# A change to a kernel

A Trainium2 kernel in raw Bass. Each change is traced through the code before it is run; then its result is given, and at the end why.

## The inputs

From the reference program:

~~~python
kernel_name = 'mk_conv_seq_d2_conv_nchw256_r2_6fe9de'
~~~

The reference program's inputs, by name, type and shape:

~~~text
x: float32 [8, 128, 32, 32]
L0_conv_norm_w: float32 [128]
L0_conv_norm_b: float32 [128]
L0_conv_wq: float32 [128, 128]
L0_conv_bq: float32 [128]
L0_conv_wk: float32 [128, 128]
L0_conv_bk: float32 [128]
L0_conv_wv: float32 [128, 128]
L0_conv_bv: float32 [128]
L0_conv_wp: float32 [128, 128]
L0_conv_bp: float32 [128]
L1_conv_w1: float32 [49, 32]
L1_conv_b1: float32 [32]
L1_conv_w2: float32 [32, 3]
L1_conv_b2: float32 [3]
L1_conv_wr: float32 [128, 128]
~~~

## The kernel

This version passes the check below. Parts that the changes do not touch are left out, as marked.

~~~python
from contextlib import ExitStack
import numpy as np
import concourse.bass as bass
from concourse import mybir
F32 = mybir.dt.float32
F32R = mybir.dt.float32r
ALU = mybir.AluOpType
ACT = mybir.ActivationFunctionType
AX = mybir.AxisListType
B, C, SIDE = 8, 128, 32
N = SIDE * SIDE
P = 128
HALF = 512
TILES = N // P
# ... lines 15 to 17 left out
TAPS = 7
NK = TAPS * TAPS
KEPS = 1e-8
NZ = 7
CH = 16 * NZ
NF = (NK + 1) // 2
UA = 2 * CH + 2 * NF
UB = 4 * NZ
UR = UA + TILES * UB
UO = CH
def ana_cols(t):
    def pair(k):
        return 2 * UA + UB * (2 * k + 1)
    own = min(t, TILES - 1 - t)
# ... lines 32 to 37 left out
UW = sum(2 * UA + UB * (2 * k + 1) for k in range(TILES // 2))
# ... lines 39 to 41 left out
T_END = T_COS + N
K_MID, K_LO, K_ROWS = 32, 64, 96
# ... lines 44 to 50 left out
ML_P2, ML_P = 0, 1
ML_ABS, ML_BIG = 3, 5
ML_TINY, ML_RB = 6, 7
ML_S, ML_A = 8, 10
ML_SQ, ML_N2, ML_NR = 12, 14, 15
ML_M, ML_D = 16, 17
# ... lines 57 to 59 left out
ML_UV = 25
ML_LAM, ML_L2 = 27, 28
ML_E, ML_K, ML_RS = 29, 30, 31
# ... lines 63 to 68 stand in the diff
    def rounded(v):
        bits = v.view(np.uint32)
# ... lines 71 to 74 left out
def shape_tables():
# ... lines 76 to 86 left out
        for row in range(SIDE):
# ... lines 88 to 93 left out
    centre = taps[:NF]
    for t in range(TILES):
        start, _, at = ana_cols(t)
        over = start + UO - at
        own = start + UA + UB * t if t < TILES // 2 else start
        for hl in range(4):
            hh = 4 * t + hl
            for w in range(SIDE):
                row = hl * SIDE + w
# ... lines 103 to 107 left out
    syn = np.zeros((P, T_END))
# ... lines 109 to 128 left out
    gam = np.zeros((K_ROWS, GAM + NK * NK))
# ... lines 130 to 134 left out
    for row in range(CH):
# ... lines 136 to 151 left out
    syn = np.concatenate([syn_hi[:, near], syn_lo[:, near], syn_hi[:, far], syn_lo[:, far]], 1)
# ... lines 153 to 155 left out
def attention_filter_kernel(nc, x, norm_w, norm_b, wq, bq, wk, bk, wv, bv, wp, bp, w1, b1, w2, b2,
# ... lines 157 to 159 left out
    with ExitStack() as ctx:
        def sb(name, shape, dt=F32):
            return ctx.enter_context(nc.sbuf_tensor(name, shape, dt))
# ... lines 163 to 166 left out
        def over(*groups):
            held = []
            for names in groups[:-1]:
                with ExitStack() as phase:
# ... lines 171 to 189 stand in the diff
             ("RTH", [P, 4 * P], F32R), ("RTL", [P, 4 * P], F32R),
             ("VTH", [P, 4 * P], F32R), ("VTL", [P, 4 * P], F32R),
# ... lines 192 to 215 left out
        MINUS_HALF, ONE = sb("MINUS_HALF", [P, 1]), sb("ONE", [P, 1])
        PLUS_HALF = sb("PLUS_HALF", [P, 1])
        UNUSED = sb("UNUSED", [P, 1])
        NMX, RS, RI = sb("NMX", [P, 2]), sb("RS", [P, 4]), sb("RI", [P, 4])
        W1, B1, W2 = sb("W1", [NK, HID]), sb("B1", [HID, 1]), sb("W2", [HID, 3])
        B2 = sb("B2", [NK, 3])
        C25, W1S, HIDV = sb("C25", [NF, B]), sb("W1S", [NF, HID]), sb("HIDV", [HID, B])
        ML = sb("ML", [NK, ML_END, B])
# ... lines 224 to 229 left out
        QI, KI, VI, RI_ = 0, 1, 2, 3
        def s_bank(t):
# ... lines 232 to 251 stand in the diff
        s = {n: sem(n) for n in names}
        block = ctx.enter_context(nc.Block())
# ... lines 254 to 271 left out
        def _(sp):
            sp.dma_start(MISC[:], misc).then_inc(s["d_misc"], 16)
            for i, w in ((0, wq), (1, wk), (4, wr)):
                sp.dma_start(WRAW[:, i, :], w).then_inc(s["d_w"], 16)
            sp.wait_ge(s["d_vec"], 16 * 6)
            sp.dma_start(W1[:], w1).then_inc(s["d_mlp"], 16)
            sp.dma_start(B1[:], b1.rearrange("(c a) -> c a", a=1)).then_inc(s["d_mlp"], 16)
            sp.dma_start(W2[:], w2).then_inc(s["d_mlp"], 16)
            sp.dma_start(B2[:], b2.rearrange("(a c) -> a c", a=1).broadcast_to([NK, 3]))\
                .then_inc(s["d_mlp"], 16)
# ... lines 282 to 291 stand in the diff
                    .then_inc(s["d_out"], 16)
            for h in range(2):
                half = slice(h * HALF, (h + 1) * HALF)
                sp.wait_ge(s["v_o"], 2 * (B - 1) + h + 1)
                sp.dma_start(out_v[:, B - 1, half], X[:, (B - 1) * N + h * HALF:][:, 0:HALF])\
                    .then_inc(s["d_out"], 16)
            sp.wait_ge(s["d_out"], 16 * (B + 1))
        @block.tensor
        def _(pe):
            def mm(o, a, b_, start, stop):
                return pe.matmul(o, a, b_, start=start, stop=stop)
            pe.wait_ge(s["d_misc"], 16)
# ... lines 304 to 383 left out
            def out_project(p, h, nxt):
# ... lines 385 to 403 left out
            def features(t, o):
                start, width, at = ana_cols(t)
                cols = slice(start, start + width)
                for n, (a, r) in enumerate(passes(XTH[:, t, :], XTL[:, t, :],
                                                  ANH[:, cols], ANL[:, cols])):
                    ins = pe.matmul(o[:, at:at + width], a, r, start=t == FIRST and n == 0,
                                    stop=t == LAST and n == 2, skip_group_check=True)
                return ins
            def analysis(p):
                pe.wait_ge(s["v_xl"], 2 * p + 2)
                pe.wait_ge(s["d_ana"], 32)
# ... lines 415 to 417 left out
            def rt(n):
                pe.wait_ge(s["g_rst"], 2 * n + 2)
                if n > 0:
                    pe.wait_ge(s["v_rtl"], n)
                else:
                    pe.wait_ge(s["v_lo"], 2 * TILES * B)
                for i, c in enumerate((1, 2, 3, 0)):
                    ins = pe.transpose(bank(4)[0:CH, i * P:(i + 1) * P],
                                       RST[:, c * CH:(c + 1) * CH], eye)
                ins.then_inc(s["p_rt"], 1)
            def r3(n):
# ... lines 429 to 435 stand in the diff
                    d_ = slice((2 + c) * P, (3 + c) * P)
                    for a, r in passes(SPH[0:CH, w], SPL[0:CH, w], RTH[0:CH, d_], RTL[0:CH, d_]):
                        ins = mm(bank(5)[:, 0:P], a, r, m == 0, m == 5)
                        m += 1
                ins.then_inc(s["p_r3"], 1)
            def v3(n):
# ... lines 442 to 450 stand in the diff
                    if i >= 2:
                        if i == 2:
                            pe.wait_ge(s["v_v3l"], n + 1)
                        w = slice(2 * P + (i - 2) * CH, 2 * P + (i - 1) * CH)
# ... lines 455 to 461 stand in the diff
                    pe.wait_ge(s["a_kbh"], n + 1)
                if n > 0:
                    pe.wait_ge(s["a_kh2"], 2 * n + h - 1)
                else:
                    pe.wait_ge(s["a_exp"], TILES * B)
                mm(bank(2 + h), KB[0:K_ROWS, :], COS[0:K_ROWS, h * HALF:(h + 1) * HALF],
                   True, True).then_inc(s["p_kh"], 1)
            def z(b, h):
                pe.wait_ge(s["v_vtl"], b + 1)
                pe.wait_ge(s["d_far"], 16)
                if b == 0 and h == 1:
                    pe.wait_ge(s["a_ur"], B + 1)
# ... lines 474 to 488 left out
            def mix(b, h, last=False):
                if last:
# ... lines 491 to 502 stand in the diff
                b0, b1 = BATCHES[g]
                for b in range(b0, b1):
                    ins = mm(o[0:NF, C25_AT + b - b0:C25_AT + b - b0 + 1],
                             R[:, b * UR + UO + 2 * CH + NF:b * UR + UO + UA],
                             MISC[:, M_MEAN:M_MEAN + 1], True, True)
                ins.then_inc(s["p_c25"], 1)
            def hidden(g, o):
                b0, b1 = BATCHES[g]
                pe.wait_ge(s["v_c25"], g + 1)
                mm(o[0:HID, HID_AT:HID_AT + b1 - b0], W1S[:], C25[:, b0:b1], True, True)\
                    .then_inc(s["p_hid"], 1)
            def parameters(g, o):
                b0, b1 = BATCHES[g]
                pe.wait_ge(s["v_hid"], g + 1)
                for j in range(3):
                    at = PAR_AT + j * (b1 - b0)
                    ins = mm(o[0:NK, at:at + b1 - b0], W2[:, j:j + 1].broadcast_to([HID, NK]),
                             HIDV[:, b0:b1], True, True)
                ins.then_inc(s["p_par"], 1)
            def kernel_sum(g, o):
                b0, b1 = BATCHES[g]
                pe.wait_ge(s["a_ex"], g + 1)
                mm(o[0:NK, SUM_AT:SUM_AT + b1 - b0], MISC[0:NK, M_ONES:M_ONES + NK],
                   ML[:, ML_K, b0:b1], True, True).then_inc(s["p_sum"], 1)
            def kernel_thirds(g, o):
                b0, b1 = BATCHES[g]
                pe.wait_ge(s["v_k"], g + 1)
                for n, w in enumerate((M_SEL, M_SELT)):
                    at = K3_AT + n * (b1 - b0)
                    ins = mm(o[0:K_ROWS, at:at + b1 - b0], MISC[0:NK, w:w + K_ROWS],
                             K[:, b0:b1], True, True)
                ins.then_inc(s["p_k3"], 1)
# ... lines 535 to 557 stand in the diff
                    pe.wait_ge(s["v_wl"], 1)
                    project(0, QI, "p_q", 0)
                    project(0, KI, "p_k", N)
                for t in range(TILES):
                    if prev and t == 0:
                        values(p, 0, 2)
                    if t >= 2:
                        pe.wait_ge(s["a_exp"], TILES * b + t - 1)
# ... lines 566 to 570 left out
                    if prev:
                        if t == 1:
# ... lines 573 to 576 left out
                            if not nxt:
                                parameters(0, bank(MISC_BANK))
# ... lines 579 to 585 stand in the diff
                            x1_transposes(p, 0)
                        if t == 4:
                            values(p, 1, 2)
                    else:
                        if t == 3:
                            pe.wait_ge(s["d_mlp"], 16 * 4)
# ... lines 592 to 594 left out
                    if t == 4:
                        if prev:
                            pe.wait_ge(s["v_xl"], 2 * p + 1)
# ... lines 598 to 615 left out
                if nxt:
                    pe.wait_ge(s["a_exp"], TILES * b + TILES - 1)
                    project(b + 1, QI, "p_q", 0)
                    pe.wait_ge(s["a_exp"], TILES * b + TILES)
                    project(b + 1, KI, "p_k", N)
                else:
                    pe.wait_ge(s["a_exp"], TILES * b + TILES - 1)
# ... lines 623 to 625 left out
                if not nxt:
# ... lines 627 to 700 stand in the diff
            act.dma_start(X[:, 0:N], x_v[0]).then_inc(s["d_x0"], 16)
            for i, w in ((3, wp), (2, wv)):
                act.dma_start(WRAW[:, i, :], w).then_inc(s["d_w2"], 16)
            for i, v in enumerate((norm_w, norm_b, bq, bk, bv, bp)):
                act.dma_start(VEC[:, i:i + 1], v.rearrange("(c a) -> c a", a=1))\
                    .then_inc(s["d_vec"], 16)
            act.wait_ge(s["g_one"], 2)
            act.wait_ge(s["g_zero"], 1)
            act.activation(UNUSED[:], ONE[:], ACT.Exp).then_inc(s["a_ur"], 1)
# ... lines 710 to 724 left out
            def out_hi(p, h, pv=PV_BANK):
                act.wait_ge(s["p_pv"], 2 * p + h + 1)
                act.activation(HNH[:, h * HALF:(h + 1) * HALF], bank(pv), ACT.Identity,
                               scale=GAO[:, 0:1]).then_inc(s["a_oh"], 1)
# ... lines 729 to 751 left out
            def misc_hi(dst, done, n, out_sem):
                act.wait_ge(s[done], n)
                act.activation(dst, bank(MISC_BANK).rearrange("p (j n) -> p j n", j=4), ACT.Copy)\
                    .then_inc(s[out_sem], 1)
# ... lines 756 to 761 left out
            def g_hi(n):
                act.wait_ge(s["v_gf"], n + 1)
                if n > 0:
                    act.wait_ge(s["p_vt"], n)
                act.activation(GH[0:CH, :], GF[0:CH, :], ACT.Copy).then_inc(s["a_gh"], 1)
            def g3_copy(n):
# ... lines 768 to 775 left out
            def khat_copy(n, h):
                act.wait_ge(s["p_kh"], 2 * n + h + 1)
                if n > 0:
                    act.wait_ge(s["g_kx"], 2 * n + h - 1)
                act.activation(KHAT[:, h * HALF:(h + 1) * HALF], bank(2 + h), ACT.Copy)\
                    .then_inc(s["a_kh2"], 1)
# ... lines 782 to 784 left out
            def z_hi(b, h):
                d_ = slice(h * HALF, (h + 1) * HALF)
                copy(ZH[:, d_], ZF[:, d_], "v_z", 2 * b + h + 1, "a_zh")
            def rt_hi(n):
                copy(RTH[0:CH, :], bank(4, HALF, CH), "p_rt", n + 1, "a_rth")
# ... lines 790 to 795 left out
            def magnitudes(g):
                b0, b1 = BATCHES[g]
# ... lines 798 to 808 stand in the diff
                b0, b1 = BATCHES[g]
                act.wait_ge(s["v_ex"], g + 1)
                act.activation(ML[:, ML_K, b0:b1], ML[:, ML_E, b0:b1], ACT.Exp, scale=-1.0)\
                    .then_inc(s["a_ex"], 1)
            def k3_hi(g, o):
                b0, b1 = BATCHES[g]
                act.wait_ge(s["p_k3"], g + 1)
                act.activation(K3[:].rearrange("p (g b) -> p g b", g=2)[:, :, b0:b1],
                               o[0:K_ROWS, K3_AT:K3_AT + 2 * (b1 - b0)]
                               .rearrange("p (g b) -> p g b", g=2), ACT.Copy)\
                    .then_inc(s["a_k3"], 1)
            def features_copy(p, bank_):
                act.wait_ge(s["p_u"], p + 1)
                act.activation(R[:, bass.ds(p * UR, UR)], bank(bank_, UR), ACT.Copy)\
                    .then_inc(s["a_ur"], 1)
# ... lines 824 to 863 left out
            def tail(p):
                et_hi(p, 7)
                out_hi(p, 0)
                k_hi(0)
# ... lines 868 to 919 stand in the diff
            TT, TS, STT = dve.tensor_tensor, dve.tensor_scalar, dve.scalar_tensor_tensor
# ... lines 921 to 959 left out
            mb = bank(MISC_BANK)
# ... lines 961 to 1002 left out
            def et_lo(b, t):
# ... lines 1004 to 1006 left out
                for k in range(2):
                    dve.wait_ge(s["a_hi"], 2 * (TILES * b + t) + k + 1)
                    part = (slice(None), h, slice(4 * k, 4 * k + 4), slice(i * P, (i + 1) * P))
                    TT(etl[part], bank(ET_BANK + k).rearrange("p (j n) -> p j n", j=4),
                       eth[part].bitcast(F32), ALU.subtract).then_inc(s["v_lo"], 1)
            def misc_lo(lo, hi, done, n, out_sem):
                dve.wait_ge(s[done], n)
                TT(lo, bank(MISC_BANK).rearrange("p (j n) -> p j n", j=4), hi.bitcast(F32),
                   ALU.subtract).then_inc(s[out_sem], 1)
# ... lines 1016 to 1021 left out
            def residual(p, h):
                dve.wait_ge(s["p_op"], 2 * p + h + 1)
                dve.wait_ge(s["v_bv"], p + 1)
                dve.wait_ge(s["g_x1"], 2 * p + 1)
                STT(out=T[:, h * HALF:(h + 1) * HALF], in0=bank(MISC_BANK),
                    scalar=BV[:, bass.ds(p, 1)], in1=X[:, bass.ds(p * N + h * HALF, HALF)],
                    op0=ALU.add, op1=ALU.add).then_inc(s["v_x1"], 1)
# ... lines 1029 to 1031 left out
            def g_full(n):
# ... lines 1033 to 1040 left out
            def g_lo(n):
                dve.wait_ge(s["v_gf"], n + 1)
                lo(GL[0:CH, :], GF[0:CH, :], GH[0:CH, :], "a_gh", n + 1, "v_gl")
            def rt_lo(n):
                lo(RTL[0:CH, :], bank(4, HALF, CH), RTH[0:CH, :], "a_rth", n + 1, "v_rtl")
# ... lines 1046 to 1049 left out
            def z_sum(b, h):
                d_ = slice(h * HALF, (h + 1) * HALF)
                dve.wait_ge(s["p_z"], 2 * b + h + 1)
                dve.wait_ge(s["g_kx"], 2 * b + h + 1)
                if b > 0:
                    dve.wait_ge(s["g_zl"], 2 * b + h - 1)
                TT(ZF[:, d_], bank(h), KX[:, d_], ALU.add).then_inc(s["v_z"], 1)
            def z_lo_last(h):
                d_ = slice(h * HALF, (h + 1) * HALF)
                lo(ZL[:, d_], ZF[:, d_], ZH[:, d_], "a_zh", 2 * (B - 1) + h + 1, "v_zl")
# ... lines 1060 to 1066 stand in the diff
                dve.wait_ge(s["a_ur"], b1 + 1)
                TT(fr, fr, fr, ALU.mult).then_inc(s["v_m2"], 1)
                dve.wait_ge(s["v_m2"], 2 * g + 1)
                TT(fr[:, :, 0:NF], fr[:, :, 0:NF], fr[:, :, NF:2 * NF], ALU.add)\
                    .then_inc(s["v_m2"], 1)
            def centre_copy(g, o):
                b0, b1 = BATCHES[g]
                dve.wait_ge(s["p_c25"], g + 1)
                dve.tensor_copy(C25[:, b0:b1], o[0:NF, C25_AT:C25_AT + b1 - b0])\
                    .then_inc(s["v_c25"], 1)
            def hidden_relu(g, o):
                b0, b1 = BATCHES[g]
                dve.wait_ge(s["p_hid"], g + 1)
                TS(HIDV[:, b0:b1], o[0:HID, HID_AT:HID_AT + b1 - b0], B1[:, 0:1], 0.0,
                   ALU.add, ALU.max).then_inc(s["v_hid"], 1)
            ml = [0]
            def small(ins):
                ml[0] += 1
                ins.then_inc(s["v_ml"], 1)
            def settle():
                dve.wait_ge(s["v_ml"], ml[0])
            def params(g, o):
                b0, b1 = BATCHES[g]
# ... lines 1090 to 1104 stand in the diff
                if part == 1:
                    small(STT(out=m(ML_ABS, 2), in0=m(ML_P, 2), scalar=-1.0, in1=m(ML_P, 2),
# ... lines 1107 to 1113 left out
                    small(dve.reciprocal(m(ML_RB), m(ML_RB)))
                    settle()
# ... lines 1116 to 1135 stand in the diff
                    settle()
                    small(TT(m(ML_SC, 2), m(ML_GE, 2), wide(ML_D, 2), ALU.mult))
# ... lines 1138 to 1142 left out
                    small(TT(m(ML_SC), m(ML_SC), m(ML_SGN), ALU.mult))
                    settle()
# ... lines 1145 to 1151 stand in the diff
                    small(STT(out=m(ML_UV + 1), in0=m(ML_SC), scalar=y_, in1=m(ML_UV + 1),
                              op0=ALU.mult, op1=ALU.add))
# ... lines 1154 to 1159 left out
                elif part == 5:
                    small(dve.reciprocal(m(ML_LAM, 2), m(ML_LAM, 2)))
                    small(TT(m(ML_UV, 2), m(ML_UV, 2), wide(ML_RN, 2), ALU.mult))
# ... lines 1163 to 1172 stand in the diff
                small(dve.reciprocal(rs, rs))
                settle()
                TT(K[:, b0:b1], ML[:, ML_K, b0:b1], rs, ALU.mult).then_inc(s["v_k"], 1)
            def k3_lo(g, o):
                b0, b1 = BATCHES[g]
                k3 = K3[K_LO:K_ROWS, :].rearrange("p (g b) -> p g b", g=2)[:, :, b0:b1]
                lo(k3, o[K_LO:K_ROWS, K3_AT:K3_AT + 2 * (b1 - b0)]
                   .rearrange("p (g b) -> p g b", g=2), k3, "a_k3", g + 1, "v_k3")
            def g_columns(g, o):
                b0, b1 = BATCHES[g]
                nb = b1 - b0
                dve.wait_ge(s["p_g1"], g + 1)
                for k in range(2):
                    dve.tensor_copy(GC.rearrange("p (b c) -> p c b", b=B)
                                    [:, k * 2 * NZ:(k + 1) * 2 * NZ, b0:b1],
                                    o[0:CH, G_AT:G_AT + 4 * NZ * nb]
                                    .rearrange("p (c b) -> p c b", b=2 * nb)
                                    [:, :, k * nb:(k + 1) * nb]).then_inc(s["v_g1"], 1)
            def g3_columns(g, o):
                b0, b1 = BATCHES[g]
                nb = b1 - b0
                at = G_AT + 4 * NZ * nb
                dve.wait_ge(s["p_g3"], g + 1)
                dve.tensor_copy(G3C[0:NK, :].rearrange("p (b c) -> p c b", b=B)[:, :, b0:b1],
                                o[0:NK, at:at + NK * nb].rearrange("p (c b) -> p c b", b=nb))\
                    .then_inc(s["v_g3"], 1)
            def image(b, cur, prev, nxt):
                p = b - 1
                mb = bank(MISC_BANK)
                if not nxt:
                    magnitudes_squared(0)
                if not prev:
# ... lines 1205 to 1223 stand in the diff
                        misc_lo(XTL[:, 0:4, :], XTH[:, 0:4, :], "a_xh", 2 * p + 1, "v_xl")
                    if t == 6:
# ... lines 1226 to 1233 left out
                    if not nxt and t == 1:
                        hidden_relu(0, mb)
                    if prev and t == 1:
# ... lines 1237 to 1242 stand in the diff
                    if nxt and t == 5:
                        group_norm_b(b + 1, MISC_BANK)
# ... lines 1245 to 1275 left out
            def tail(p):
                u = bank(LAST_U_BANK)
# ... lines 1278 to 1305 stand in the diff
                if i == 1:
                    hidden_relu(1, o)
                if i == 3:
                    kernel_norm(1, o)
# ... lines 1310 to 1326 stand in the diff
                    kernel_chain(1, 4)
                if i == 3:
# ... lines 1329 to 1331 left out
                if i == 1:
# ... lines 1333 to 1343 stand in the diff
            pool.memset(MINUS_HALF[:], -0.5).then_inc(s["g_one"], 1)
            pool.memset(ONE[:], 1.0).then_inc(s["g_one"], 1)
            pool.memset(PLUS_HALF[:], 0.5).then_inc(s["g_one"], 1)
            pool.memset(UNUSED[:], 0.0).then_inc(s["g_zero"], 1)
            pool.memset(GAO[:], 1.0).then_inc(s["g_x1"], 1)
            pool.wait_ge(s["g_one"], 1)
            def rstd(n):
                pool.wait_ge(s["v_gn"], 6 * n + 3)
                TT(GD[:], GS[:], MINUS_HALF[:], ALU.pow).then_inc(s["g_gn"], 1)
# ... lines 1353 to 1368 left out
            def keep_x1(p, h):
                pool.wait_ge(s["v_x1"], 2 * p + h + 1)
                pool.tensor_copy(X[:, bass.ds(p * N + h * HALF, HALF)],
                                 T[:, h * HALF:(h + 1) * HALF]).then_inc(s["g_x1"], 1)
# ... lines 1373 to 1388 left out
            def angle_root(g):
                b0, b1 = BATCHES[g]
                pool.wait_ge(s["g_one"], 3)
                pool.wait_ge(s["v_n2"], g + 1)
                TT(ML[:, ML_NR, b0:b1], ML[:, ML_N2, b0:b1],
                   PLUS_HALF[0:NK, :].broadcast_to([NK, b1 - b0]), ALU.pow)\
                    .then_inc(s["g_nr"], 1)
# ... lines 1396 to 1400 left out
            def image(b, cur, prev, nxt):
                p = b - 1
                for t in range(TILES):
# ... lines 1404 to 1411 left out
                    if nxt and t == 5:
                        rstd(b + 1)
# ... lines 1414 to 1446 stand in the diff
                if more > 2:
# ... lines 1448 to 1469 left out
~~~

## The check

Each version is built for the chip and then run in the instruction-level simulator with its race detector on. The run must end, and the outputs must be finite and agree with the reference within bounds. A version can fail by a data race, a semaphore race, a deadlock, NaN or inf, wrong values, a read of memory that it has not written, or a refusal by the build. The simulator fills memory that was never written with NaN and refuses most reads of bytes that still belong to an earlier tile. The race detector takes semaphore waits and drains, with what follows from them, as order. Queue order serves between TensorE's matmuls and transposes, except in the row-tile case below; on another engine it does not order a compute instruction's write after an earlier compute instruction's read, whatever the distance. It also counts as data races, when nothing orders them, two engines on one PSUM bank and 32-partition quadrant, reads included; two matmuls from different row tiles of one tiling mode into one bank and quadrant; and two Pool instructions in which different Q7 cores both read or both write the same 16 partitions, the cores being counted from each operand's start partition. A wait on an engine's compute instruction covers its earlier compute instructions. Most reads of SBUF or PSUM bytes last written under another tensor's name are refused, padding included.

## Change 1, to the kernel above

~~~diff
--- before.py
+++ after.py
@@ -63,6 +63,7 @@
 ML_END = 32
 GAM = 2 * NZ * CH
 BATCHES = ((0, B - 2), (B - 2, B))
+SMALL = 35
 S_U = 2 * (2 * P + 2 * CH)
 S_END = S_U + 4 * HALF
 def parts(a):
@@ -171,19 +172,22 @@
                     held += [phase.enter_context(nc.sbuf_tensor(*n)) for n in names]
             return held + [sb(*n) for n in groups[-1]]
         XTF, COS = over([("XTF", [P, N], F32)], [("COS", [P, N], F32R)])
+        ANHF, ANLF, ANH, ANL = over([("ANHF", [P, UW], F32), ("ANLF", [P, UW], F32)],
+                                    [("ANH", [P, UW], F32R), ("ANL", [P, UW], F32R)])
         HNH, HNL = sb("HNH", [P, N], F32R), sb("HNL", [P, N], F32R)
         VH, VL = sb("VH", [P, TILES, P], F32R), sb("VL", [P, TILES, P], F32R)
         XTH, XTL = sb("XTH", [P, TILES, P], F32R), sb("XTL", [P, TILES, P], F32R)
         R = sb("R", [P, B * UR])
-        ANH, ANL = sb("ANH", [P, UW], F32R), sb("ANL", [P, UW], F32R)
         MISC = sb("MISC", [P, M_END])
-        (E, QH, QL, KH, KL, ETH, ETL,
+        (E, QH, QL, KH, KL, ETH, ETL, SYF, _, GAMF,
          SY, RST, GC, R3S, G3S, _, GAMT, _,
          RTH, RTL, VTH, VTL, GH, GL, V3, KB, GF, G3C, _,
          ZH, ZL, ZF, _, KHAT, KX, _) = over(
             [("E", [P, 4 * N], F32), ("QH", [P, N], F32R), ("QL", [P, N], F32R),
              ("KH", [P, N], F32R), ("KL", [P, N], F32R),
              ("ETH", [P, 2 * TILES * HALF], F32R), ("ETL", [P, 2 * TILES * HALF], F32R)],
+            [("SYF", [P, S_END], F32), ("GAP", [P, 4 * N - S_END], F32),
+             ("GAMF", [P, GAM + NK * NK], F32)],
             [("SY", [P, S_END], F32R), ("RST", [P, 4 * P], F32), ("GC", [P, B * 4 * NZ], F32),
              ("R3S", [P, P], F32), ("G3S", [P, P], F32), ("GAP0", [P, 96], F32),
              ("GAMT", [P, GAM + NK * NK + 7], F32R), ("GAP1", [P, 120], F32),
@@ -232,20 +236,21 @@
             return PS[:, (t % 2) * N:(t % 2 + 1) * N]
         def bank(i, n=HALF, parts=P):
             return PS[0:parts, i * HALF:i * HALF + n]
-        ET_BANK, PV_BANK, MISC_BANK = 4, 6, 7
+        ET_BANK, PV_BANK, MISC_BANK, NET_BANK = 4, 6, 7, 7
         C25_AT, HID_AT, PAR_AT, SUM_AT, K3_AT, G_AT = 0, 16, 32, 64, 96, 0
         GN1_AT, GN2_AT, GN3_AT, W1S_AT = 256, 288, 304, 320
         LAST_PV_BANK, LAST_U_BANK = 0, 1
-        MIX_BANK = (5, 7)
+        def mix_bank(b, h):
+            return bank(7 if b == B - 1 and h == 1 else 5)
         names = """
-            d_x0 d_xs d_xt d_w d_w2 d_vec d_misc d_ana d_cos d_near d_far d_mlp d_gam d_out
+            d_x0 d_xs d_xt d_w d_w2 d_vec d_misc d_ana d_cos d_near d_far d_mlp d_gam d_gam3 d_out
             g_one g_zero p_wt v_wpt v_wt p_bvp v_bvp v_bqs a_wh v_wl p_w1s v_w1s a_root
             v_st p_gn1 p_gn2 v_gn g_gn v_t a_hh v_hl g_hl
             p_q a_qh v_ql p_k a_kh v_kl p_vf a_vh g_vl
             a_oh v_ol p_op p_bv v_bv v_gao
             p_s v_mx a_exp v_ri g_scl p_tr a_hi v_lo
             p_pv v_x1 g_x1 p_xt a_xh v_xl p_u a_ur
-            v_m2 a_mag p_c25 v_c25 p_hid v_hid p_par v_par v_ml v_n2 g_nr a_lam v_ex a_ex p_sum v_k
+            v_m2 a_mag p_c25 v_c25 p_hid v_hid p_par v_ml v_n2 g_nr a_nr a_lam v_ex a_ex p_sum v_k
             p_k3 a_k3 v_k3 g_g3z p_g1 p_g3 v_g1 v_g3
             g_rst p_rt a_rth v_rtl p_r3 a_r3 a_g3s p_v3 a_v3h v_v3l v_gf a_gh v_gl p_vt a_vth v_vtl
             a_kbh p_kh a_kh2 g_kx p_z v_z a_zh g_zl v_zl p_o v_o""".split()
@@ -282,10 +287,21 @@
             sp.dma_start(XTF[:], xt[0]).then_inc(s["d_xt"], 16)
             for b in range(1, B):
                 sp.dma_start(X[:, b * N:(b + 1) * N], x_v[b]).then_inc(s["d_xs"], 16)
+            sp.dma_start(ANHF[:], anah).then_inc(s["d_ana"], 16)
+            sp.dma_start(ANLF[:], anal).then_inc(s["d_ana"], 16)
             with sp.Fori(1, B) as b:
                 sp.wait_ge(s["g_hl"], 2 * b)
                 sp.dma_start(XTF[:], xt[bass.ds(b, 1), :, :].rearrange("a p n -> (a p) n"))\
                     .then_inc(s["d_xt"], 16)
+            sp.wait_ge(s["g_vl"], 2 * B)
+            sp.dma_start(XTF[:], cos).then_inc(s["d_cos"], 16)
+            sp.wait_ge(s["p_s"], TILES * B)
+            sp.dma_start(GAMF[0:K_ROWS, 0:GAM], gam[:, 0:GAM]).then_inc(s["d_gam"], 16)
+            sp.dma_start(GAMF[0:K_ROWS, GAM:GAM + NK * NK], gam[:, GAM:GAM + NK * NK])\
+                .then_inc(s["d_gam3"], 16)
+            sp.wait_ge(s["p_tr"], 2 * TILES * B)
+            sp.dma_start(SYF[:, 0:S_U], syn[:, 0:S_U]).then_inc(s["d_near"], 16)
+            sp.dma_start(SYF[:, S_U:S_END], syn[:, S_U:S_END]).then_inc(s["d_far"], 16)
             with sp.Fori(0, B - 1) as b:
                 sp.wait_ge(s["v_o"], 2 * b + 2)
                 sp.dma_start(out_v[:, bass.ds(b, 1), :], X[:, bass.ds(b * N, N)])\
@@ -429,7 +445,7 @@
                 pe.wait_ge(s["v_rtl"], n + 1)
                 pe.wait_ge(s["d_near"], 16)
                 if n > 1:
-                    pe.wait_ge(s["v_o"], 2 * n - 3)
+                    pe.wait_ge(s["v_o"], 2 * n - 2)
                 m = 0
                 for c in range(2):
                     w = slice(c * P, (c + 1) * P)
@@ -442,9 +458,10 @@
                 pe.wait_ge(s["a_r3"], n + 1)
                 pe.wait_ge(s["a_g3s"], n + 1)
                 mm(bank(5)[:, P:2 * P], G3S, R3S, True, True).then_inc(s["p_v3"], 1)
-            def vt(n):
-                pe.wait_ge(s["v_gl"], n + 1)
-                for i in range(4):
+            def vt(n, half):
+                if half == 0:
+                    pe.wait_ge(s["v_gl"], n + 1)
+                for i in (2 * half, 2 * half + 1):
                     d_ = slice(i * P, (i + 1) * P)
                     g = slice(i * CH, (i + 1) * CH)
                     jobs = list(passes(GH[0:CH, g], GL[0:CH, g], RTH[0:CH, d_], RTL[0:CH, d_]))
@@ -455,7 +472,8 @@
                         jobs += [(SPH[:, w], V3[:]), (SPL[0:NK, w], V3[0:NK, :])]
                     for m, (a, r) in enumerate(jobs):
                         ins = mm(bank(6)[0:CH, d_], a, r, m == 0, m == len(jobs) - 1)
-                ins.then_inc(s["p_vt"], 1)
+                if half == 1:
+                    ins.then_inc(s["p_vt"], 1)
             def khat(n, h):
                 if h == 0:
                     pe.wait_ge(s["d_cos"], 16)
@@ -491,12 +509,12 @@
                     pe.wait_ge(s["v_zl"], h + 1)
                 else:
                     pe.wait_ge(s["g_zl"], 2 * b + h + 1)
-                if b > 0:
-                    pe.wait_ge(s["v_o"], 2 * b + h - 1)
+                if h == 1 and not last:
+                    pe.wait_ge(s["v_o"], 2 * b + 1)
                 d_ = slice(h * HALF, (h + 1) * HALF)
                 for m, (a, r) in enumerate(passes(WH[:, RI_, :], WL[:, RI_, :],
                                                   ZH[:, d_], ZL[:, d_])):
-                    ins = mm(bank(MIX_BANK[h]), a, r, m == 0, m == 2)
+                    ins = mm(mix_bank(b, h), a, r, m == 0, m == 2)
                 ins.then_inc(s["p_o"], 1)
             def centre(g, o):
                 pe.wait_ge(s["a_mag"], g + 1)
@@ -535,23 +553,27 @@
             def k3_of(g, n):
                 b0, b1 = BATCHES[g]
                 return K3[:].rearrange("p (g b) -> p g b", g=2)[:, 0:n, b0:b1]
-            def border_one(g, o):
+            def border_one(g, o, part):
                 n = 2 * (BATCHES[g][1] - BATCHES[g][0])
-                pe.wait_ge(s["v_k3"], g + 1)
-                pe.wait_ge(s["d_gam"], 16)
-                for i in range(2 * NZ):
+                if part == 0:
+                    pe.wait_ge(s["v_k3"], g + 1)
+                    pe.wait_ge(s["d_gam"], 16)
+                for i in range(NZ * part, NZ * (part + 1)):
                     ins = mm(o[0:CH, G_AT + i * n:G_AT + (i + 1) * n],
                              GAMR[:, i * CH:(i + 1) * CH], k3_of(g, 2), True, True)
-                ins.then_inc(s["p_g1"], 1)
-            def border_two(g, o):
+                if part == 1:
+                    ins.then_inc(s["p_g1"], 1)
+            def border_two(g, o, part):
                 n = BATCHES[g][1] - BATCHES[g][0]
                 at = G_AT + 4 * NZ * n
-                if g == 0:
-                    pe.wait_ge(s["v_g1"], 2)
-                for i in range(NK):
+                if part == 0:
+                    pe.wait_ge(s["v_g1"], 2 * g + 2)
+                    pe.wait_ge(s["d_gam3"], 16)
+                for i in range(NK * part // 4, NK * (part + 1) // 4):
                     ins = mm(o[0:NK, at + i * n:at + (i + 1) * n],
                              GAM3R[:, i * NK:(i + 1) * NK], k3_of(g, 1), True, True)
-                ins.then_inc(s["p_g3"], 1)
+                if part == 3:
+                    ins.then_inc(s["p_g3"], 1)
             def image(b, cur, prev, nxt):
                 p = b - 1
                 if not prev:
@@ -579,7 +601,7 @@
                         if t == 2:
                             values(p, 1, 0)
                             if not nxt:
-                                pe.wait_ge(s["v_par"], 1)
+                                pe.wait_ge(s["v_ml"], 3)
                             out_project(p, 0, nxt)
                         if t == 3:
                             values(p, 1, 1)
@@ -627,74 +649,78 @@
                     kernel_thirds(0, bank(0))
             attention(image, pe)
             def tail(p):
+                g = bank(LAST_U_BANK)
                 values(p, 0, 2)
                 transposes(p, 7)
-                border_one(0, bank(LAST_U_BANK))
+                border_one(0, g, 0)
+                border_one(0, g, 1)
                 values(p, 0, 3)
                 rt(0)
                 values(p, 1, 0, pv=LAST_PV_BANK)
+                border_two(0, g, 0)
                 out_project(p, 0, False)
                 values(p, 1, 1, pv=LAST_PV_BANK)
-                border_two(0, bank(LAST_U_BANK))
+                border_two(0, g, 1)
                 x1_transposes(p, 0)
                 values(p, 1, 2, pv=LAST_PV_BANK)
-                r3(0)
+                border_two(0, g, 2)
                 khat(0, 0)
                 values(p, 1, 3, pv=LAST_PV_BANK)
-                v3(0)
-                khat(0, 1)
+                border_two(0, g, 3)
+                r3(0)
+                out_project(p, 1, False)
                 pe.wait_ge(s["v_g3"], 1)
                 pe.wait_ge(s["v_xl"], 2 * p + 1)
                 for k in TILE_ORDER[:TILES // 2]:
-                    features(k, bank(LAST_U_BANK))
-                out_project(p, 1, False)
-                vt(0)
+                    features(k, g)
                 x1_transposes(p, 1)
-                rt(1)
-                z(0, 0)
+                v3(0)
+                khat(0, 1)
+                vt(0, 0)
+                vt(0, 1)
                 pe.wait_ge(s["v_xl"], 2 * p + 2)
                 for k in TILE_ORDER[TILES // 2:]:
-                    ins = features(k, bank(LAST_U_BANK))
+                    ins = features(k, g)
                 ins.then_inc(s["p_u"], 1)
+                rt(1)
             def step(i, more):
-                small = bank(MIX_BANK[1])
-                if i > 0:
-                    z(i, 0)
+                o = bank(NET_BANK)
+                z(i, 0)
+                if i == 4:
+                    border_one(1, o, 0)
                 if more:
                     r3(i + 1)
+                if i == 1:
+                    hidden(1, o)
+                if i == 3:
+                    kernel_sum(1, o)
                 z(i, 1)
-                if i in (1, 3, 4):
-                    pe.wait_ge(s["v_o"], 2 * i)
                 if i == 1:
-                    hidden(1, small)
-                if i == 3:
-                    kernel_sum(1, small)
+                    parameters(1, o)
                 if i == 4:
-                    border_one(1, small)
-                    border_two(1, small)
+                    border_one(1, o, 1)
                 if more:
                     v3(i + 1)
                     khat(i + 1, 0)
                     khat(i + 1, 1)
                     if i == 0:
-                        centre(1, small)
-                    if i == 1:
-                        parameters(1, small)
+                        centre(1, o)
                     if i == 3:
-                        kernel_thirds(1, small)
-                    vt(i + 1)
+                        kernel_thirds(1, o)
+                    vt(i + 1, 0)
                 mix(i, 0, last=more == 0)
+                if i == 4:
+                    border_two(1, o, 0)
+                if more:
+                    vt(i + 1, 1)
+                if i == 4:
+                    border_two(1, o, 1)
                 if more > 1:
                     rt(i + 2)
-                if i == 0:
-                    pe.wait_ge(s["v_c25"], 2)
-                if i == 1:
-                    pe.wait_ge(s["v_par"], 2)
-                if i == 3:
-                    pe.wait_ge(s["v_k3"], 2)
+                mix(i, 1, last=more == 0)
                 if i == 4:
-                    pe.wait_ge(s["v_g3"], 2)
-                mix(i, 1, last=more == 0)
+                    border_two(1, o, 2)
+                    border_two(1, o, 3)
             synthesis(tail, step)
         @block.scalar
         def _(act):
@@ -798,11 +824,17 @@
                 act.wait_ge(s["v_m2"], 2 * g + 2)
                 act.activation(FR[:, b0:b1, NF:2 * NF], FR[:, b0:b1, 0:NF], ACT.Sqrt)\
                     .then_inc(s["a_mag"], 1)
-                act.wait_ge(s["a_ur"], 1)
-                act.activation(UNUSED[:], ONE[:], ACT.Exp).then_inc(s["a_root"], 1)
+                if g == 0:
+                    act.wait_ge(s["a_ur"], 1)
+                    act.activation(UNUSED[:], ONE[:], ACT.Exp).then_inc(s["a_root"], 1)
+            def angle_root(g):
+                b0, b1 = BATCHES[g]
+                act.wait_ge(s["v_n2"], g + 1)
+                act.activation(ML[:, ML_NR, b0:b1], ML[:, ML_N2, b0:b1], ACT.Sqrt)\
+                    .then_inc(s["a_nr"], 1)
             def lam(g):
                 b0, b1 = BATCHES[g]
-                act.wait_ge(s["v_par"], g + 1)
+                act.wait_ge(s["v_ml"], SMALL * g + 3)
                 act.activation(ML[:, ML_LAM, b0:b1], ML[:, ML_P2, b0:b1], ACT.Exp)\
                     .then_inc(s["a_lam"], 1)
             def kernel_exp(g):
@@ -868,52 +900,54 @@
                 rt_hi(0)
                 g_hi(0)
                 misc_hi(XTH[:, 0:4, :], "p_xt", 2 * p + 1, "a_xh")
+                khat_copy(0, 0)
+                out_hi(p, 1, LAST_PV_BANK)
                 g3_copy(0)
                 r3_copy(0)
-                khat_copy(0, 0)
-                out_hi(p, 1, LAST_PV_BANK)
+                misc_hi(XTH[:, 4:8, :], "p_xt", 2 * p + 2, "a_xh")
                 v3_hi(0)
                 khat_copy(0, 1)
                 k_hi(1)
                 g3_copy(1)
                 vt_hi(0)
-                misc_hi(XTH[:, 4:8, :], "p_xt", 2 * p + 2, "a_xh")
+                features_copy(p, LAST_U_BANK)
+                g_hi(1)
                 rt_hi(1)
-                g_hi(1)
-                z_hi(0, 0)
-                features_copy(p, LAST_U_BANK)
-            small = bank(MIX_BANK[1])
+            o = bank(NET_BANK)
             def step(i, more):
-                if more and i > 0:
+                if more and 0 < i < 5:
                     g_hi(i + 1)
+                if i == 0:
+                    magnitudes(1)
                 if more:
                     r3_copy(i + 1)
-                if i > 0:
-                    z_hi(i, 0)
-                else:
-                    magnitudes(1)
+                z_hi(i, 0)
+                if i == 5:
+                    g3_copy(6)
+                    g_hi(6)
                 if more:
                     v3_hi(i + 1)
                 z_hi(i, 1)
                 if more > 1 and i != 4:
                     g3_copy(i + 2)
+                if i == 6:
+                    g_hi(7)
                 if more:
                     khat_copy(i + 1, 0)
                     khat_copy(i + 1, 1)
                 if i == 3:
-                    k3_hi(1, small)
+                    k3_hi(1, o)
                 if more > 1:
                     k_hi(i + 2)
-                if i == 4:
-                    g3_copy(6)
                 if more:
                     vt_hi(i + 1)
-                if more > 1:
-                    rt_hi(i + 2)
                 if i == 1:
+                    angle_root(1)
                     lam(1)
                 if i == 2:
                     kernel_exp(1)
+                if more > 1:
+                    rt_hi(i + 2)
             synthesis(tail, step)
         @block.vector
         def _(dve):
@@ -1060,7 +1094,7 @@
             def result(b, h):
                 dve.wait_ge(s["p_o"], 2 * b + h + 1)
                 xs = X[:, bass.ds(b * N + h * HALF, HALF)]
-                TT(xs, bank(MIX_BANK[h]), xs, ALU.add).then_inc(s["v_o"], 1)
+                TT(xs, mix_bank(b, h), xs, ALU.add).then_inc(s["v_o"], 1)
             def magnitudes_squared(g):
                 b0, b1 = BATCHES[g]
                 fr = FR[:, b0:b1, :]
@@ -1090,15 +1124,21 @@
                 dve.wait_ge(s["p_par"], g + 1)
                 for j, row in enumerate((ML_P, ML_P + 1, ML_P2)):
                     at = PAR_AT + j * (b1 - b0)
-                    small(TS(ML[:, row, b0:b1], o[0:NK, at:at + b1 - b0], B2[:, j:j + 1],
-                             None, ALU.add))
+                    to = ML[:, row, b0:b1] if row == ML_P2 else rows(g, row, 1)[:, 0, :]
+                    small(TS(to, o[0:NK, at:at + b1 - b0], B2[:, j:j + 1], None, ALU.add))
                 settle()
-                TS(ML[:, ML_P2, b0:b1], ML[:, ML_P2, b0:b1], 1.0, None, ALU.mult)\
-                    .then_inc(s["v_par"], 1)
+            def rows(g, i, n):
+                b0, b1 = BATCHES[g]
+                if g == 0:
+                    return ML[:, i:i + n, b0:b1]
+                return bank(NET_BANK, HALF, NK)[:, 256:256 + 2 * ML_END] \
+                    .rearrange("p (r b) -> p r b", r=ML_END)[:, i:i + n, :]
             def kernel_chain(g, part):
                 b0, b1 = BATCHES[g]
                 def m(i, n=1):
-                    return ML[:, i:i + n, b0:b1]
+                    return rows(g, i, n)
+                def own(i):
+                    return ML[:, i:i + 1, b0:b1]
                 def wide(i, n):
                     return m(i).broadcast_to([NK, n, b1 - b0])
                 x_, y_ = MISC[0:NK, M_XY:M_XY + 1], MISC[0:NK, M_XY + 1:M_XY + 2]
@@ -1116,20 +1156,20 @@
                     small(TT(m(ML_S, 4), m(ML_P, 4), wide(ML_RB, 4), ALU.mult))
                     settle()
                 elif part == 2:
-                    p1 = ML[:, ML_S + 1:ML_S + 4:2, b0:b1]
+                    p1 = m(ML_S + 1, 3)[:, 0:3:2, :]
                     small(TT(p1, p1, wide(ML_TINY, 2), ALU.add))
                     settle()
                     small(TT(m(ML_SQ, 2), m(ML_S, 2), m(ML_S, 2), ALU.mult))
                     settle()
-                    TT(m(ML_N2), m(ML_SQ), m(ML_SQ + 1), ALU.add).then_inc(s["v_n2"], 1)
+                    TT(own(ML_N2), m(ML_SQ), m(ML_SQ + 1), ALU.add).then_inc(s["v_n2"], 1)
                     small(TS(m(ML_GE), m(ML_S + 1), 0.0, None, ALU.is_lt))
                     small(TS(m(ML_GE + 1), m(ML_S + 1), 0.0, None, ALU.is_ge))
                     small(TS(m(ML_SGN), m(ML_S), 0.0, None, ALU.is_ge))
                     settle()
                     small(TS(m(ML_SGN), m(ML_SGN), 2.0, -1.0, ALU.mult, ALU.add))
                 elif part == 3:
-                    dve.wait_ge(s["g_nr"], g + 1)
-                    small(TT(m(ML_M), m(ML_A + 1), m(ML_NR), ALU.add))
+                    dve.wait_ge(s["a_nr" if g else "g_nr"], 1)
+                    small(TT(m(ML_M), m(ML_A + 1), own(ML_NR), ALU.add))
                     settle()
                     small(TT(m(ML_D), m(ML_M), m(ML_A), ALU.subtract))
                     small(TT(m(ML_NN), m(ML_M), m(ML_M), ALU.mult))
@@ -1145,7 +1185,9 @@
                 elif part == 4:
                     small(TS(m(ML_UV, 2), m(ML_SC, 2), x_, None, ALU.mult))
                     dve.wait_ge(s["a_lam"], g + 1)
-                    small(TS(m(ML_L2), m(ML_LAM), KEPS, None, ALU.add))
+                    small(TS(m(ML_L2), own(ML_LAM), KEPS, None, ALU.add))
+                    if g:
+                        small(TS(m(ML_LAM), own(ML_LAM), 1.0, None, ALU.mult))
                     settle()
                     small(STT(out=m(ML_UV), in0=m(ML_SC + 1), scalar=y_, in1=m(ML_UV),
                               op0=ALU.mult, op1=ALU.subtract))
@@ -1163,10 +1205,10 @@
                     settle()
                     small(TT(m(ML_UV, 2), m(ML_UV, 2), m(ML_LAM, 2), ALU.mult))
                     settle()
-                    TT(m(ML_E), m(ML_UV), m(ML_UV + 1), ALU.add).then_inc(s["v_ex"], 1)
+                    TT(own(ML_E), m(ML_UV), m(ML_UV + 1), ALU.add).then_inc(s["v_ex"], 1)
             def kernel_norm(g, o):
                 b0, b1 = BATCHES[g]
-                rs = ML[:, ML_RS, b0:b1]
+                rs = rows(g, ML_RS, 1)[:, 0, :]
                 dve.wait_ge(s["p_sum"], g + 1)
                 small(TS(rs, o[0:NK, SUM_AT:SUM_AT + b1 - b0], KEPS, None, ALU.add))
                 settle()
@@ -1205,19 +1247,6 @@
                     project_lo(QL, QH, 0, BQS[:, 0:1], "a_qh", "v_ql", b)
                     project_lo(KL, KH, N, VEC[:, 3:4], "a_kh", "v_kl", b)
                 for t in range(TILES):
-                    if not nxt:
-                        if t == 2:
-                            params(0, mb)
-                        if t == 3:
-                            kernel_chain(0, 1)
-                        if t == 4:
-                            kernel_chain(0, 2)
-                        if t == 5:
-                            kernel_chain(0, 3)
-                        if t == 6:
-                            kernel_chain(0, 4)
-                        if t == 7:
-                            kernel_chain(0, 5)
                     if prev and t == 3:
                         residual(p, 0)
                     if prev and t == 4:
@@ -1237,6 +1266,18 @@
                         et_lo(p, 7)
                     if t >= 2:
                         et_lo(b, t - 2)
+                    if not nxt:
+                        if t == 2:
+                            params(0, mb)
+                            kernel_chain(0, 1)
+                        if t == 3:
+                            kernel_chain(0, 2)
+                        if t == 5:
+                            kernel_chain(0, 3)
+                        if t == 6:
+                            kernel_chain(0, 4)
+                        if t == 7:
+                            kernel_chain(0, 5)
                     if nxt and t == 2:
                         dve.wait_ge(s["d_xs"], 16 * (B - 1))
                         stats(b + 1)
@@ -1278,28 +1319,30 @@
                 et_lo(p, 7)
                 g_columns(0, u)
                 out_lo(p, 0)
+                rt_lo(0)
                 g_full(0)
-                rt_lo(0)
                 residual(p, 0)
                 g_lo(0)
-                g3_columns(0, u)
                 misc_lo(XTL[:, 0:4, :], XTH[:, 0:4, :], "a_xh", 2 * p + 1, "v_xl")
                 g_full(1)
                 out_lo(p, 1, LAST_PV_BANK)
+                g3_columns(0, u)
+                residual(p, 1)
+                misc_lo(XTL[:, 4:8, :], XTH[:, 4:8, :], "a_xh", 2 * p + 2, "v_xl")
                 v3_lo(0)
-                residual(p, 1)
                 vt_lo(0)
-                misc_lo(XTL[:, 4:8, :], XTH[:, 4:8, :], "a_xh", 2 * p + 2, "v_xl")
+                magnitudes_squared(1)
+                g_lo(1)
                 rt_lo(1)
-                g_lo(1)
-                z_sum(0, 0)
-                magnitudes_squared(1)
-            o = bank(MIX_BANK[1])
+            o = bank(NET_BANK)
             def step(i, more):
-                if i > 0:
-                    z_sum(i, 0)
-                    if more:
-                        g_lo(i + 1)
+                z_sum(i, 0)
+                if i == 5:
+                    g_columns(1, o)
+                    g_full(6)
+                    g3_columns(1, o)
+                if more and i > 0:
+                    g_lo(i + 1)
                 if i == 2:
                     kernel_chain(1, 3)
                 z_sum(i, 1)
@@ -1310,17 +1353,15 @@
                 if not more:
                     z_lo_last(0)
                     z_lo_last(1)
-                if i == 4:
-                    g3_columns(1, o)
-                    g_columns(1, o)
                 if more:
                     v3_lo(i + 1)
                 if i == 1:
                     params(1, o)
-                if more > 1:
+                if more > 1 and i != 4:
                     g_full(i + 2)
                 if i == 0:
                     centre_copy(1, o)
+                result(i, 0)
                 if i == 1:
                     kernel_chain(1, 1)
                 if i == 2:
@@ -1333,11 +1374,11 @@
                     kernel_chain(1, 2)
                 if i == 2:
                     kernel_chain(1, 5)
-                result(i, 0)
                 if more > 1:
                     rt_lo(i + 2)
                 result(i, 1)
             synthesis(tail, step)
+            assert ml[0] == 2 * SMALL + 1
         @block.gpsimd
         def _(pool):
             TT = pool.tensor_tensor
@@ -1414,33 +1455,21 @@
                     scale(b, t)
                     if prev and t == 3:
                         keep_x1(p, 0)
-                    if not prev and t == 7:
-                        pool.dma_start(ANH[:], anah).then_inc(s["d_ana"], 16)
-                        pool.dma_start(ANL[:], anal).then_inc(s["d_ana"], 16)
-                    if not nxt and t == 4:
+                    if not nxt and t == 3:
                         angle_root(0)
-                    if not nxt and t == 6:
-                        pool.wait_ge(s["g_vl"], 2 * B)
-                        pool.dma_start(COS[:], cos).then_inc(s["d_cos"], 16)
             attention(image, pool)
             def tail(p):
-                pool.wait_ge(s["p_s"], TILES * B)
-                pool.dma_start(GAMT[0:K_ROWS, 0:GAM + NK * NK], gam).then_inc(s["d_gam"], 16)
                 rst(0)
-                pool.dma_start(SY[:, 0:S_U], syn[:, 0:S_U]).then_inc(s["d_near"], 16)
-                pool.dma_start(SY[:, S_U:S_END], syn[:, S_U:S_END]).then_inc(s["d_far"], 16)
                 pool.memset(G3S, 0.0).then_inc(s["g_g3z"], 1)
                 keep_x1(p, 0)
                 rst(1)
                 k_x1(0, 0)
+                keep_x1(p, 1)
                 k_x1(0, 1)
-                keep_x1(p, 1)
                 rst(2)
             def step(i, more):
                 if more:
                     z_lo(i, 0)
-                    if i == 2:
-                        angle_root(1)
                     z_lo(i, 1)
                     k_x1(i + 1, 0)
                     k_x1(i + 1, 1)
~~~

### Trace

1. Hunks in order.
 - `SMALL = 35` is added.
 - `over` pairs XTF/COS as before, and now ANHF, ANLF (F32) with ANH, ANL (F32R). A phase SYF, GAP, GAMF is put between the E group and the SY group.
 - NET_BANK = 7 and `mix_bank` give bank 5, or bank 7 for the last half. Semaphores: d_gam3 and a_nr in, v_par out.
 - SP takes over six constant loads, written to ANHF, ANLF, XTF, GAMF, SYF.
 - PE: `r3` waits v_o 2n-2. `vt` splits in halves. `mix` changes its v_o wait. The borders split in parts. Tail and step are reordered.
 - ACT: Sqrt `angle_root`, `lam` waiting on v_ml, reordering.
 - DVE: `rows` puts group 1 of the small network in PSUM bank 7. The chain moves in `image`; tail and step are reordered.
 - Pool: six loads and `angle_root(1)` go.

2. Do the overlays coincide? S_U = 2*(256+224) = 960 and S_END = 960+2048 = 3008. GAP is 4096-3008 = 1088, so GAMF begins at word 4096. In the SY group 3008+512+224+128+128+96 = 4096, so GAMT begins at 4096 as well. ANHF/ANLF and ANH/ANL have equal shapes, as do XTF and COS. Physically the bytes match, so the scheme is deliberate: an SP DMA cannot cast, so the F32 name is the target and the F32R name is read.

3. Are the new loads early enough and late enough?
 - cos into XTF waits `g_vl` 2B = 16, the wait Pool had before.
 - GAMF covers words 4096 to 8065, the QH..KL area, and waits `p_s` 64. These operands are read last by the score matmuls, which p_s counts.
 - SYF lies over E and waits `p_tr` 128, after all transposes.
 - ANHF is fresh space.
 These orders match the old ones, and SP's own earlier waits need nothing from the tail. No cycle appears.

4. Under which name are those bytes written before the first read? ANH: the old writer `pool.dma_start(ANH[:], anah)` is removed, and the only writer printed now is `sp.dma_start(ANHF[:], anah)`. The reader `features` takes `ANH[:, cols], ANL[:, cols]`. So its read, from image 1 on for p = 0, meets bytes last written as ANHF. COS: the writer is `sp.dma_start(XTF[:], cos)`, the reader `KB[0:K_ROWS, :], COS[0:K_ROWS, ...]` in `khat`. Again the names differ. `SPH` and `GAMR` are defined in lines left out, but the writes to `SY` and `GAMT` are gone too. The check refuses most reads of bytes last written under another tensor's name. Nothing printed rewrites ANH or COS under its own name. This is met on every schedule, and first in `features(…)` for p = 0.

5. The PSUM chain for group 1. `rows(1, ...)` is bank 7, columns 256 to 320, float32, 4-byte writes, so writing is legal. But `small(TT(m(ML_SQ, 2), m(ML_S, 2), m(ML_S, 2), ALU.mult))` now has both tensor inputs in PSUM. The Trainium skill's PSUM page says a VectorE instruction may take at most one such input, and that with two the second reads as zeros without error. So group 1's filter is wrong at least, or the build refuses. Whether the builder tests this is not shown. The place is reached in step 1, much later than `features` of image 1.

6. Counts. `lam` waits `SMALL * g + 3`: for g = 0 that is 3, the three small instructions of `params`. For g = 1 it is 38. The assert wants 71, that is 35+35+1, and the extra one is the LAM copy under `if g:`. Parts of the chain are left out, so the 35 cannot be counted. `out_project` waits v_ml 3, satisfied by `params(0, mb)` at t = 2 on DVE. The chain runs after `et_lo(b, 0)`, whose inputs do not need out_project of the same t. No deadlock shows.

7. Bank 5 with `vt` split. The wait `pe.wait_ge(s["v_v3l"], n + 1)` stands under `if i == 2`, and half 0 runs i = 0, 1 only. In step 0 PE does v3(1), khat(1, 0), khat(1, 1), vt(1, 0), then mix(0, 0) into bank 5. v3(1) wrote `bank(5)[:, P:2 * P]`, which `v3_hi` and `v3_lo` (bodies left out) would have to take out. Does anything before mix(0, 0) order that? mix waits g_zl 1, which rests on z_hi(0, 0), before v3_hi(1) on ACT. vt(1, 0) waits v_gl 2, from g_lo(1) in the tail. khat(1, h) waits a_kh2 of at most 2. z(0, 1) waits v_vtl 1. None covers v3_hi(1) or v3_lo(1). So the matmul may overwrite bank 5 while it is read, a data race. The old code ran the whole of vt(i+1) before mix.

8. `r3(n)` waits v_o 2n-2: for n = 2 it is 2, both results of image 0, and both halves now use bank 5. `mix(b, 1)` waits v_o 2b+1, the result of half 0. Those close. The last mix takes bank 7 after the network has ended.

9. Bank 7 between engines. `parameters(1)` comes after v_hid 2 and before DVE's chain, which starts on p_par 2. `kernel_sum(1)` waits a_ex 2, which follows v_ex 2 at the chain's end. `kernel_thirds` waits v_k 2, `border_one` v_k3 2, and `border_two` v_g1 4. These hold.

10. Weighing. Three faults stand: the reads of ANH and COS under a name that nobody writes, the two-PSUM-input operations, and mix(0, 0) over unread v3 output. The naming fault is certain and comes in image 1, before the tail. The race and the zero input come in the synthesis steps. A build refusal over two PSUM inputs would come earlier still, but no printed line or message supports such a test. The forecast is a refused read of another tensor's bytes, with the race next.

Verdict before the run: it reads memory that it has not written, or goes out of bounds (chance of passing: 4 in 100).

### Result

The version was refused by the build.

~~~text
AssertionError: scalar_tensor_tensor: in0 and in1 cannot both be in PSUM; an instruction reads at most one non-scalar input from PSUM (copy one to SBUF first)
  line 1380, in _: synthesis(tail, step)
  line 269, in synthesis: step(i, min(3, B - 1 - i))
  line 1366, in step: kernel_chain(1, 1)
  line 1146, in kernel_chain: small(STT(out=m(ML_ABS, 2), in0=m(ML_P, 2), scalar=-1.0, in1=m(ML_P, 2),
~~~

## Trying a fix

Step 5 found this fault at another line. The message's line 1146 is the `ML_ABS` operation of `kernel_chain(1, 1)`, called at 1366: `in0` and `in1` are both `m(ML_P, 2)`, placed in bank 7 by `rows`. Group 1 needs `ML` for every such pair.

~~~diff
--- before.py
+++ after.py
@@ -1130,8 +1130,5 @@
             def rows(g, i, n):
                 b0, b1 = BATCHES[g]
-                if g == 0:
-                    return ML[:, i:i + n, b0:b1]
-                return bank(NET_BANK, HALF, NK)[:, 256:256 + 2 * ML_END] \
-                    .rearrange("p (r b) -> p r b", r=ML_END)[:, i:i + n, :]
+                return ML[:, i:i + n, b0:b1]
             def kernel_chain(g, part):
                 b0, b1 = BATCHES[g]
@@ -1187,6 +1184,4 @@
                     dve.wait_ge(s["a_lam"], g + 1)
                     small(TS(m(ML_L2), own(ML_LAM), KEPS, None, ALU.add))
-                    if g:
-                        small(TS(m(ML_LAM), own(ML_LAM), 1.0, None, ALU.mult))
                     settle()
                     small(STT(out=m(ML_UV), in0=m(ML_SC + 1), scalar=y_, in1=m(ML_UV),
@@ -1379,5 +1374,5 @@
                 result(i, 1)
             synthesis(tail, step)
-            assert ml[0] == 2 * SMALL + 1
+            assert ml[0] == 2 * SMALL
         @block.gpsimd
         def _(pool):
~~~

With `rows` in `ML`, no operand pair of the chain lies in PSUM. The `ML_LAM` copy would become an unordered write in place after a read, so it goes, and the total becomes 70 if 35 per group is right. The build should finish, but step 4's reads of `ANH` and `COS`, written as `ANHF` and `XTF`, likely show next, and step 7's race on bank 5 remains. A pass is unlikely. Chance of passing: 5 in 100.

The patched version read memory that it had not written, or went out of bounds.

~~~text
RuntimeError: Attempt to read data for sbuf tensor ANH (id: 12) accessed memory that's potentially conflicting with
  - ANHF (line 172, 
~~~

### A second try, on top of the first

The first fault is gone; step 4's now shows. The message, cut after `(line 172, `, refuses reading `ANH`, id 12, over `ANHF` bytes. The SP loads write F32 names. Pool can cast, so it writes `ANH`, `ANL`, `COS`, `GAMT` and `SY` again. Step 7's race needs `v_v3l` i + 2 before `mix(i, 0)`. Two deadlocks lie behind. PE step 4 waits `v_g1` 4, but DVE's `g_columns(1, o)` follows `z_sum(5, 0)`, which waits for PE's `z(5, 0)`. A count of 2 frees PE; `g3_columns` then goes first, so its `p_g3` wait covers bank 7. In step 6 `g_lo(7)` waits `a_gh` 8, while `g_hi(7)` follows `z_hi(6, 1)`, which needs the later `z_sum(6, 1)`; `g_hi(7)` moves forward.

~~~diff
--- before.py
+++ after.py
@@ -173,6 +173,5 @@
             return held + [sb(*n) for n in groups[-1]]
         XTF, COS = over([("XTF", [P, N], F32)], [("COS", [P, N], F32R)])
-        ANHF, ANLF, ANH, ANL = over([("ANHF", [P, UW], F32), ("ANLF", [P, UW], F32)],
-                                    [("ANH", [P, UW], F32R), ("ANL", [P, UW], F32R)])
+        ANH, ANL = sb("ANH", [P, UW], F32R), sb("ANL", [P, UW], F32R)
         HNH, HNL = sb("HNH", [P, N], F32R), sb("HNL", [P, N], F32R)
         VH, VL = sb("VH", [P, TILES, P], F32R), sb("VL", [P, TILES, P], F32R)
@@ -180,5 +179,5 @@
         R = sb("R", [P, B * UR])
         MISC = sb("MISC", [P, M_END])
-        (E, QH, QL, KH, KL, ETH, ETL, SYF, _, GAMF,
+        (E, QH, QL, KH, KL, ETH, ETL,
          SY, RST, GC, R3S, G3S, _, GAMT, _,
          RTH, RTL, VTH, VTL, GH, GL, V3, KB, GF, G3C, _,
@@ -187,6 +186,4 @@
              ("KH", [P, N], F32R), ("KL", [P, N], F32R),
              ("ETH", [P, 2 * TILES * HALF], F32R), ("ETL", [P, 2 * TILES * HALF], F32R)],
-            [("SYF", [P, S_END], F32), ("GAP", [P, 4 * N - S_END], F32),
-             ("GAMF", [P, GAM + NK * NK], F32)],
             [("SY", [P, S_END], F32R), ("RST", [P, 4 * P], F32), ("GC", [P, B * 4 * NZ], F32),
              ("R3S", [P, P], F32), ("G3S", [P, P], F32), ("GAP0", [P, 96], F32),
@@ -288,19 +285,8 @@
             for b in range(1, B):
                 sp.dma_start(X[:, b * N:(b + 1) * N], x_v[b]).then_inc(s["d_xs"], 16)
-            sp.dma_start(ANHF[:], anah).then_inc(s["d_ana"], 16)
-            sp.dma_start(ANLF[:], anal).then_inc(s["d_ana"], 16)
             with sp.Fori(1, B) as b:
                 sp.wait_ge(s["g_hl"], 2 * b)
                 sp.dma_start(XTF[:], xt[bass.ds(b, 1), :, :].rearrange("a p n -> (a p) n"))\
                     .then_inc(s["d_xt"], 16)
-            sp.wait_ge(s["g_vl"], 2 * B)
-            sp.dma_start(XTF[:], cos).then_inc(s["d_cos"], 16)
-            sp.wait_ge(s["p_s"], TILES * B)
-            sp.dma_start(GAMF[0:K_ROWS, 0:GAM], gam[:, 0:GAM]).then_inc(s["d_gam"], 16)
-            sp.dma_start(GAMF[0:K_ROWS, GAM:GAM + NK * NK], gam[:, GAM:GAM + NK * NK])\
-                .then_inc(s["d_gam3"], 16)
-            sp.wait_ge(s["p_tr"], 2 * TILES * B)
-            sp.dma_start(SYF[:, 0:S_U], syn[:, 0:S_U]).then_inc(s["d_near"], 16)
-            sp.dma_start(SYF[:, S_U:S_END], syn[:, S_U:S_END]).then_inc(s["d_far"], 16)
             with sp.Fori(0, B - 1) as b:
                 sp.wait_ge(s["v_o"], 2 * b + 2)
@@ -568,5 +554,5 @@
                 at = G_AT + 4 * NZ * n
                 if part == 0:
-                    pe.wait_ge(s["v_g1"], 2 * g + 2)
+                    pe.wait_ge(s["v_g1"], 2)
                     pe.wait_ge(s["d_gam3"], 16)
                 for i in range(NK * part // 4, NK * (part + 1) // 4):
@@ -709,4 +695,6 @@
                         kernel_thirds(1, o)
                     vt(i + 1, 0)
+                if more:
+                    pe.wait_ge(s["v_v3l"], i + 2)
                 mix(i, 0, last=more == 0)
                 if i == 4:
@@ -916,5 +904,5 @@
             o = bank(NET_BANK)
             def step(i, more):
-                if more and 0 < i < 5:
+                if more and i > 0 and i != 5:
                     g_hi(i + 1)
                 if i == 0:
@@ -931,6 +919,4 @@
                 if more > 1 and i != 4:
                     g3_copy(i + 2)
-                if i == 6:
-                    g_hi(7)
                 if more:
                     khat_copy(i + 1, 0)
@@ -1334,7 +1320,7 @@
                 z_sum(i, 0)
                 if i == 5:
+                    g3_columns(1, o)
                     g_columns(1, o)
                     g_full(6)
-                    g3_columns(1, o)
                 if more and i > 0:
                     g_lo(i + 1)
@@ -1453,7 +1439,20 @@
                     if not nxt and t == 3:
                         angle_root(0)
+                    if not prev and t == 7:
+                        pool.dma_start(ANH[:], anah).then_inc(s["d_ana"], 16)
+                        pool.dma_start(ANL[:], anal).then_inc(s["d_ana"], 16)
+                    if not nxt and t == 6:
+                        pool.wait_ge(s["g_vl"], 2 * B)
+                        pool.dma_start(COS[:], cos).then_inc(s["d_cos"], 16)
             attention(image, pool)
             def tail(p):
+                pool.wait_ge(s["p_s"], TILES * B)
+                pool.dma_start(GAMT[0:K_ROWS, 0:GAM], gam[:, 0:GAM]).then_inc(s["d_gam"], 16)
+                pool.dma_start(GAMT[0:K_ROWS, GAM:GAM + NK * NK], gam[:, GAM:GAM + NK * NK])\
+                    .then_inc(s["d_gam3"], 16)
                 rst(0)
+                pool.wait_ge(s["p_tr"], 2 * TILES * B)
+                pool.dma_start(SY[:, 0:S_U], syn[:, 0:S_U]).then_inc(s["d_near"], 16)
+                pool.dma_start(SY[:, S_U:S_END], syn[:, S_U:S_END]).then_inc(s["d_far"], 16)
                 pool.memset(G3S, 0.0).then_inc(s["g_g3z"], 1)
                 keep_x1(p, 0)
~~~

Every constant is again written under the name it is read by, on the queue that passed before, with its old places and waits. `v3_lo(i + 1)` needs nothing from `mix(i, 0)`, so the added wait closes no cycle, and the two printed cycles are cut. What stays open is the reordered tail and the waits in left-out bodies such as `g_full`, `rst` and `g3_copy`, where another race or cycle may still hide. A pass is somewhat likelier than not. Chance of passing: 57 in 100.

The patched version passed the check.

The run confirms the patched version as a whole for the check; it was not run on a chip. The PSUM breach and the name fault are cured; no run tested the bank 5 wait or either deadlock hunk alone. "With its old places and waits" is false: `gam` is split and a `p_tr` wait is new. Given up are the SP loads and group 1's PSUM rows. Running `vt(i + 1, 1)` before `mix(i, 0)` was another place to mend.

## Why change 1 failed

The deciding rule for the build is the limit of one tensor input from PSUM in a VectorE instruction, which the Trainium skill's PSUM page also gives. Before the change `m` returned a slice of `ML` in SBUF for both groups, and group 0's chain still goes through the same lines unharmed.

The first try's run showed the second rule, the check's own: for most reads, bytes must be read under the name under which they were last written. Before the change Pool wrote `ANH`, `ANL`, `COS`, `GAMT` and `SY` under those names, with F32R destinations. A load issued from SP cannot cast, and the F32 aliases that served it broke the rule. The message names `ANH` alone; for the other names this is inferred from the printed writes, and `SPH` and `GAMR` are defined in lines left out.

On a chip. The build refuses this version, so no program exists and nothing reaches a chip.

The trace in hindsight. Step 5 found the rule and a real breach of it, but quoted part 2 of the chain, where part 1 has the first one. Step 10 then set the build refusal aside because no line showed such a test. The check lists a refusal by the build, and a build comes before any simulated read, so this breach had to be ranked ahead of step 4's.

Step 4's fault came next, as the first try's run showed. Step 2 called the overlay deliberate, which proved nothing about its names.

Step 3 said that the new orders match the old ones. For `anah` and `anal` they do not: Pool issued these loads at `t == 7` of image 0, while SP issues them before its first loop.

Step 7's race follows from the printed waits, provided that the left-out bodies of `v3_hi` and `v3_lo` read bank 5; no run met it. The patched version closes it with a wait on `v_v3l` before `mix(i, 0)`.

Step 9 was wrong to say that the `v_g1` wait of `border_two` holds. PE would wait for 4 in its step 4, before `z(5, 0)`, while the only printed call of `g_columns(1, o)` stands in DVE's step 5, behind `z_sum(5, 0)`.

The trace did not follow ACT and DVE through step 6 of the synthesis, where `g_hi(7)` and `g_lo(7)` form a second cycle with `z_hi(6, 1)` and `z_sum(6, 1)`. Neither deadlock was met in a run.

To carry over. When a change moves VectorE scratch from SBUF to PSUM through a helper such as `rows`, go through every instruction that uses it and count the tensor inputs now in PSUM. Rank a breach of the one-input limit ahead of any fault that only a run can meet. When calls move between steps, follow each wait to the call that raises its semaphore, and check that this call does not stand behind a wait for something that the waiter's engine does only later.
